# Layer-normed cross-attention, then a SiLU recurrence with output projection, both with residuals

A Trainium2 kernel in raw Bass, and a series of changes to it. Each change is traced through the code, then its result is given.

The kernel normalizes and projects 4096 tokens and 3202 context keys padded to 3328, then runs softmax attention in 32 units of one head pair and one 512-token block. A tail over 16 groups of 256 tokens adds the output projection to the residual, normalizes again and forms `u`, which the scalar engine stores step-major in `u_low` and token-major in `u_high`. The recurrence `v = silu(A(u + v))` runs over 256 chunks of 16 tokens at once, with 12 warm-up steps from zero; a test on the chunk ends sets `flag`, and a token-by-token fallback runs when the test fails. Final matmuls on split operands form the modulated result, and the vector engine adds it to the residual. Each engine has its own instruction stream in one `Block`, and hand-placed semaphores order every buffer in the shared arena and every PSUM bank.

## The inputs

The reference program's inputs, by name, type and shape:

~~~text
x: float32 [1, 4096, 512]
ctx_1024: float32 [1, 3202, 512]
itok_BxS2_4_31999: int32 [1, 3202]
ctxb_2048x64: float32 [1, 3202, 64]
L0_xattn_A: float32 [64, 64]
L0_xattn_Bmat: float32 [512, 64]
L0_xattn_Cmat: float32 [64, 512]
L0_xattn_W_in: float32 [512, 512]
L0_xattn_b_in: float32 [512]
L0_xattn_W_qkv: float32 [1536, 512]
L0_xattn_b_qkv: float32 [1536]
L0_xattn_W_o: float32 [512, 512]
L0_xattn_b_o: float32 [512]
L0_xattn_W_prog: float32 [512, 64]
L0_xattn_b_prog: float32 [512]
L0_xattn_g1: float32 [512]
L0_xattn_beta1: float32 [512]
L0_xattn_g2: float32 [512]
L0_xattn_beta2: float32 [512]
~~~

## The kernel

This version passes the check below. Parts that the changes do not touch are left out, as marked.

~~~python
from contextlib import ExitStack
import concourse.bass as bass
from concourse import mybir
F32 = mybir.dt.float32
F32R = mybir.dt.float32r
I32 = mybir.dt.int32
ALU = mybir.AluOpType
ACT = mybir.ActivationFunctionType
AX_X = mybir.AxisListType.X
P = 128
T = 4096
KEYS = 3202
NT = -(-KEYS // P)
KPAD = NT * P
H = 512
FC = H // P
NH = 8
HD = H // NH
SD = 64
EPS = 1e-5
SCALE = HD ** -0.5
GT = 2
GW = GT * P
X_G = T // GW
C_G = KPAD // GW
NG = X_G + C_G
X_SLOTS = 8
OG_SLOTS = 3
AHEAD = 5
LN_SLOTS = 6
QB = 512
QT = QB // P
PAIRS = NH // 2
BLOCKS = T // QB
UNITS = BLOCKS * PAIRS
NJ = NT // 2
PAD_SCORE = -2.0 ** 100
TAIL = 6 * QB
TAIL_N = KEYS - TAIL
NM = 6 * QT + 2
M_LEAD = 4
M_FIRST = NM + 2 * M_LEAD
def maxima_of(u, j):
    if u == 0:
        first, last = M_FIRST * j // NJ, M_FIRST * (j + 1) // NJ
    else:
        first = M_FIRST + 2 * (NJ * (u - 1) + j)
        last = first + 2
    return [(i // NM + 1, i % NM) for i in range(first, min(last, NM * (UNITS - 1)))]
def turn_step(u):
    return NJ - M_LEAD if u else NM * NJ // M_FIRST + 1
PAIR_ORDER = [2, 3, 0, 1]
K_PARTS = 4
A_TILES = [1, 5, 9, 13, 17, 21, 24]
B_TILES = [3, 7, 11, 15, 19]
P_TILES = [t for t in range(NT) if t not in A_TILES + B_TILES]
P_SUMS = len(P_TILES) + 1
PT_SLOTS = 6
def added(u, t):
    return u > 0 and t % 2 == 1
def tiles_added(u):
    return NJ * max(u - 1, 0)
LCH = 16
NCH = T // LCH
WARM = 12
SCAN_FROM = LCH - WARM
SCAN_TO = 2 * LCH - 1
TOL2 = 2.0 ** -38
MOD_LO = 96
def wait(eng, sem, value):
    if value > 0:
        eng.wait_ge(sem, value)
def projected(n):
    return 4 * (n + 1) if n < X_G else 4 * X_G + 6 * (n + 1 - X_G)
def x_slot(n):
    return n % X_SLOTS if n < NG - 1 else (NG - 1 - 4) % X_SLOTS
def x_before(n):
    return n - X_SLOTS if n < NG - 1 else n - 4
def x_turn(n):
    return sum(x_slot(m) == x_slot(n) for m in range(n + 1))
def unit(w):
    return w % BLOCKS, PAIR_ORDER[w // BLOCKS]
def k_slot(w):
    return PAIRS - 2 + w // BLOCKS % 2
def p_sum(u, t):
    return P_SUMS * u + P_TILES.index(t) + 1
def a_sum(u, t):
    return 16 * ((len(A_TILES) + 1) * (u // 2) + A_TILES.index(t) + 1)
def b_sum(u, t):
    return 16 * (len(B_TILES) * u + B_TILES.index(t) + 1)
def build(nc, x, ctx, ctxb, w_qkv_t, w_o_t, w_in, bmat, w_prog_t, a_t, cmat, cols, bo_rows, b_prog, out):
    es = ExitStack()
    with es:
        base = -(-nc.sbuf_base // 32) * 32
        es.enter_context(nc.sbuf_tensor("arena", [P, 53200], F32))
        def at(name, shape, offset, dt=F32):
            return nc.alloc_sbuf_tensor_at(name, shape, dt, offset=base + 4 * offset)
        def sem(name):
            return es.enter_context(nc.semaphore(name))
        q_scratch = nc.dram_tensor("q_scratch", [BLOCKS, 2, PAIRS, P, QB], F32).ap()
        k_scratch = nc.dram_tensor("k_scratch", [2, P, 2, KPAD], F32).ap()
        m_scratch = nc.dram_tensor("m_scratch", [2, 2, QB], F32).ap()
        r_scratch = nc.dram_tensor("r_scratch", [2, 2, QB], F32).ap()
        o_scratch = nc.dram_tensor("o_scratch", [BLOCKS, 2, PAIRS, P, QB], F32).ap()
        VV = PAIRS * 2 * KPAD
        RR = VV + NT * H
# ... lines 107 to 117 left out
        def xs(n):
            return x_slots[x_slot(n)]
        def wq(lo):
            return kk[:, 0, lo, 0:FC * H].rearrange("p (c n) -> p c n", c=FC)
        def q_stage(slot, lo):
            return kk[:, 1 + slot, lo, 0:FC * GW].rearrange("p (c k) -> p c k", c=FC)
        def n_part(slot, lo):
            return kk[:, :, lo, TAIL:KPAD] if slot else n0[:, lo]
# ... lines 126 to 180 left out
        def x1(d):
            return x1_first[:, GT * d:GT * (d + 1)] if d < 10 else x1_last[:, GT * (d - 10):GT * (d - 9)]
# ... lines 183 to 191 left out
        c_aug = at("c_aug", [SD + 1, H], RR + 7360)
        at_sb = at("at_sb", [P, SD], RR + 7872)
        mean = at("mean", [SD, 1], RR + 8000)
        flag_f = at("flag_f", [1, 2], RR + 8008)
        flag = at("flag", [1, 1], RR + 8016, I32)
        u_low, v_all = su[0:SD, 0:T], su[SD:2 * SD, 0:T]
        end1 = work[SD:2 * SD, 0:NCH]
        diff = work[SD:2 * SD, NCH:2 * NCH]
        ends = work[0:SD, 512:512 + NCH]
        bound = work[0:SD, 768:768 + NCH]
        excess = xn[0:SD, 0, 0:NCH]
        u_tokens = u_low.rearrange("p (k c) -> p c k", c=NCH)
        uv_steps = su[:, :].rearrange("p (k c) -> p k c", c=NCH)
        v_steps = v_all.rearrange("p (k c) -> p k c", c=NCH)
        v_seq = su_seq[SD:2 * SD, :]
        u_steps = u_high[SD:2 * SD, :].rearrange("p (c k) -> p k c", k=LCH)
        s_steps = s_all[0:SD, :].rearrange("p (c k) -> p k c", k=LCH)
        g1, be1, g2, be2, bq, bk, bv_, bin_ = (col[:, i, :] for i in range(8))
        ps = es.enter_context(nc.psum_tensor("ps", [P, 8, 512], F32))
# ... lines 211 to 227 left out
        added_a = [sem("added_a_0"), sem("added_a_1")]; added_b = sem("added_b"); added_p = sem("added_p"); sum_spread = sem("sum_spread")
        den_taken = sem("den_taken"); den8_loaded = sem("den8_loaded"); rden_ready = sem("rden_ready")
        rden_stored = sem("rden_stored"); rdenb_loaded = sem("rdenb_loaded"); o_taken = sem("o_taken"); o_scaled = sem("o_scaled")
        o_hi = sem("o_hi"); o_lo = sem("o_lo"); o_stored = sem("o_stored")
        wo_loaded = sem("wo_loaded"); bo_loaded = sem("bo_loaded"); wo_hi = sem("wo_hi"); wo_lo = sem("wo_lo")
        bvb_ready = sem("bvb_ready"); bo_mm = sem("bo_mm"); bo_ready = sem("bo_ready")
        og_loaded = [sem(f"og_loaded_{i}") for i in range(OG_SLOTS)]; x2_loaded = [sem("x2_loaded_0"), sem("x2_loaded_1")]
        xb_ready = sem("xb_ready"); y_done = sem("y_done"); x1_ready = sem("x1_ready")
        ln2_ready = sem("ln2_ready"); normed2 = sem("normed2"); n2_turned = sem("n2_turned"); n2t_ready = sem("n2t_ready")
        u_done = sem("u_done"); u_ready = sem("u_ready")
        mod_loaded = sem("mod_loaded"); cb_summed = sem("cb_summed"); mean_mm = sem("mean_mm"); mean_ready = sem("mean_ready")
        mod_mm = sem("mod_mm"); mod_ready = sem("mod_ready")
        c_cleared = sem("c_cleared"); c_hi = sem("c_hi"); c_ready = sem("c_ready")
        z_done = sem("z_done"); silu_done = sem("silu_done"); st_ready = sem("st_ready")
        u_low_ready = sem("u_low_ready"); v_cleared = sem("v_cleared"); v_started = sem("v_started"); seq_set = sem("seq_set"); seq_hi = sem("seq_hi"); seq_lo = sem("seq_lo"); cmp_step = sem("cmp_step"); sums_done = sem("sums_done"); flag_ready = sem("flag_ready"); tick = sem("tick")
        seq_z = sem("seq_z"); seq_silu = sem("seq_silu"); seq_st = sem("seq_st")
        s_hi = sem("s_hi"); s_lo = sem("s_lo"); f_done = sem("f_done"); f_added = sem("f_added"); stored = sem("stored")
        block = es.enter_context(nc.Block())
        def halves(ap):
            return ap.rearrange("p (c k) -> p c k", c=2)
        def scan_halves():
            return ((h, slice(h * NCH // 2, (h + 1) * NCH // 2)) for h in (0, 1))
        @block.sync
        def _(sp):
            def load_xs(n):
                wait(sp, turned, 2 * (x_before(n) + 1))
                src = x.rearrange("(g t p) f -> g p t f", p=P, t=GT)[n] if n < X_G \
                    else ctx.rearrange("(g t p) f -> g p t f", p=P, t=GT)[n - X_G]
                sp.dma_start(xs(n)[:, :, :], src).then_inc(xs_loaded[x_slot(n)], 16)
            def store_q(n):
                sp.wait_ge(q_ready, FC * (n + 1))
                b, half = n // 2, n % 2
                for lo in (0, 1):
                    sp.dma_start(q_scratch[b, lo].rearrange("c p k -> p c k")[:, :, half * GW:(half + 1) * GW],
                                 q_stage(n % 2, lo).bitcast(F32)).then_inc(q_stored[n % 2], 16)
            def load_qh(w):
                b, p = unit(w)
                sp.dma_start(qh[w % 3][:, :].bitcast(F32), q_scratch[b, 0, p]).then_inc(qh_loaded[w % 3], 16)
            def load_ql(w):
                b, p = unit(w)
                sp.dma_start(ql[w % 2][:, :].bitcast(F32), q_scratch[b, 1, p]).then_inc(ql_loaded[w % 2], 16)
            def store_k(g):
                for p in (0, 1):
                    sp.wait_ge(k_ready, FC * g + (p + 1))
                    keys = slice(g * GW, (g + 1) * GW)
                    sp.dma_start(k_scratch[p][:, :, keys], kk[:, p, :, keys].bitcast(F32)).then_inc(k_stored, 16)
            def spread_shift(w):
                sp.wait_ge(shift_ready, w + 1)
                sp.dma_start(m_scratch[w % 2], sh[w % 2][0:HD + 1:HD, :].bitcast(F32)).then_inc(sh_stored, 16)
                sp.wait_ge(sh_stored, 16 * w)
                wait(sp, shifted, tiles_added(w - 1))
                sp.dma_start(shb[w % 2][:, :, :], m_scratch[w % 2:w % 2 + 1].to_broadcast([P, 2, QB])).then_inc(shb_loaded, 16)
            def fold_den(u):
                sp.wait_ge(den_taken, u + 1)
                for h in (0, 1):
                    sp.dma_start(den8[HD * h:HD * (h + 1), :],
                                 den_sb[HD * h:HD * h + 1, :].rearrange("o (p j) -> o p j", j=8)).then_inc(den8_loaded, 16)
            def spread_rden(u):
                sp.wait_ge(rden_ready, u + 1)
                sp.dma_start(r_scratch[u % 2].rearrange("h (p j) -> (h p) j", j=8), rden8[:, :]).then_inc(rden_stored, 16)
                sp.wait_ge(rden_stored, 16 * (u + 1))
                wait(sp, o_scaled, u)
                for h in (0, 1):
                    sp.dma_start(rdenb[HD * h:HD * (h + 1), :], r_scratch[u % 2, h:h + 1].to_broadcast([HD, QB]))\
                        .then_inc(rdenb_loaded, 16)
            def load_k(pi, part):
                sp.wait_ge(k_stored, 32 * C_G)
                keys = slice(part * KPAD // K_PARTS, (part + 1) * KPAD // K_PARTS)
                sp.dma_start(kk[:, pi, :, keys].bitcast(F32), k_scratch[PAIR_ORDER[pi]][:, :, keys]).then_inc(k_loaded, 16)
# ... lines 297 to 327 left out
            def store_o(u):
                b, p = unit(u)
                sp.wait_ge(o_lo, u + 1)
                sp.dma_start(o_scratch[b].rearrange("l c p k -> c p l k")[p], ost[:, :, :].bitcast(F32)).then_inc(o_stored, 16)
            def load_og(d):
                for lo in (0, 1):
                    src = o_scratch[d // 2, lo].rearrange("c p k -> p c k")[:, :, (d % 2) * GW:(d % 2 + 1) * GW]
                    sp.dma_start(og[:, d % OG_SLOTS, lo].bitcast(F32), src).then_inc(og_loaded[d % OG_SLOTS], 16)
            def load_x2(d):
                sp.dma_start(xb[:, d % 2], x.rearrange("(g t p) f -> g p t f", p=P, t=GT)[d])\
                    .then_inc(x2_loaded[d % 2], 16)
# ... lines 339 to 369 left out
            for d in range(2, X_G):
# ... lines 371 to 377 left out
                if d == 8:
                    fold_den(UNITS - 1)
                if d == 7:
                    sp.dma_start(cb_sb[:, :, :], ctxb).then_inc(mod_loaded, 16)
                    sp.dma_start(wp_sb[:, :], w_prog_t).then_inc(mod_loaded, 16)
                    sp.dma_start(bp[:, :], b_prog).then_inc(mod_loaded, 16)
                    sp.dma_start(c_aug[0:SD, :], cmat).then_inc(mod_loaded, 16)
                    for half in (0, 1):
                        sp.dma_start(at_sb[half * SD:(half + 1) * SD, :], a_t).then_inc(mod_loaded, 16)
                if d == 11:
                    spread_rden(UNITS - 1)
                if d == 13:
                    store_o(UNITS - 1)
            for d in range(X_G):
                sp.wait_ge(f_added, GT * (d + 1))
                sp.dma_start(out.rearrange("(g t p) f -> g p t f", p=P, t=GT)[d],
                             x1(d)).then_inc(stored, 16)
            sp.wait_ge(stored, 16 * X_G)
        @block.gpsimd
        def _(pool):
# ... lines 398 to 407 left out
            nc.gpsimd.memset(ones_row[0:1, :].bitcast(F32), 1.0)
            nc.gpsimd.memset(ones_row[HD:HD + 1, :].bitcast(F32), 1.0).then_inc(ones_set, 1)
            pool.wait_ge(ones_set, 2)
            for w in (1, 2):
# ... lines 412 to 450 left out
            def add_b(u):
                acc = accp[u % 2]
                pool.wait_ge(added_b, 16 * len(B_TILES) * (u + 1))
                pool.wait_ge(added_p, P_SUMS * (u + 1) - 1)
                nc.gpsimd.tensor_tensor(acc[:, :], acc[:, :], accb[:, :], ALU.add).then_inc(added_p, 1)
            def send_sum(u):
                pool.wait_ge(added_p, P_SUMS * (u + 1))
                pool.wait_ge(added_a[u % 2], a_sum(u, A_TILES[-1]))
                nc.gpsimd.dma_start(acca[u % 2][:, :], accp[u % 2][:, :], accum_op=ALU.add).then_inc(added_a[u % 2], 16)
            def scale_o(u):
                pool.wait_ge(rdenb_loaded, 32 * (u + 1))
                pool.wait_ge(o_taken, u + 1)
                nc.gpsimd.tensor_tensor(oraw[:, :], oraw[:, :], rdenb[:, :], ALU.mult).then_inc(o_scaled, 1)
            def low_o(u):
                pool.wait_ge(o_hi, u + 1)
                nc.gpsimd.tensor_tensor(ost[:, 1], oraw[:, :], ost[:, 0].bitcast(F32), ALU.subtract).then_inc(o_lo, 1)
            def add_bias(d):
                pool.wait_ge(x2_loaded[d % 2], 16 * (d // 2 + 1))
                for t in range(GT):
                    ins = nc.gpsimd.tensor_tensor(xb[:, d % 2, t], xb[:, d % 2, t], bo[:, :], ALU.add)
                ins.then_inc(xb_ready, 1)
# ... lines 472 to 482 left out
                        low_o(u - 1)
                    if t == 23 and u == UNITS - 1:
                        pool.wait_ge(bo_ready, 1)
                        for d in (0, 1):
                            add_bias(d)
                add_b(u)
                send_sum(u)
            for d in range(2, X_G):
                add_bias(d)
                if d == 11:
                    scale_o(UNITS - 1)
                if d == 13:
                    low_o(UNITS - 1)
            for d in range(X_G):
                pool.wait_ge(s_hi, d + 1)
                nc.gpsimd.tensor_tensor(s1[SD:2 * SD, d % 2], s_all[0:SD, d * GW:(d + 1) * GW],
                                        s1[0:SD, d % 2].bitcast(F32), ALU.subtract).then_inc(s_lo, 1)
        @block.scalar
        def _(act):
            def norm(n):
                act.wait_ge(ln_ready, n + 1)
                for t in range(GT):
                    ins = nc.scalar.activation(xs(n)[:, t], xs(n)[:, t], ACT.Identity,
                                               bias=nmr1[:, n // 2 % 2, n % 2 * GT + t:n % 2 * GT + t + 1],
                                               scale=ya1[:, n // 2 % 2, n % 2 * GT + t:n % 2 * GT + t + 1])
                ins.then_inc(normed, 1)
            def high_n(n):
                if n > 1:
                    act.wait_ge(proj_done, projected(n - 2))
                for k in (0, 1):
                    act.wait_ge(turned, 2 * n + (k + 1))
                    nc.scalar.activation(n_part(n % 2, 0)[:, 2 * k:2 * k + 2], halves(ps[:, k, :]), ACT.Copy)\
                        .then_inc(n_hi, 1)
            def high_q(n, chunks):
                wait(act, q_stored[n % 2], 32 * (n // 2))
                if n == 0:
                    act.wait_ge(bias_ready, 1)
                for c in chunks:
                    act.wait_ge(proj_done, projected(n - 1) + (c + 1))
                    nc.scalar.activation(q_stage(n % 2, 0)[:, c], ps[:, 2 + c, 0:GW], ACT.Identity,
                                         bias=bqkv[:, 0, c:c + 1]).then_inc(q_hi, 1)
            def take_v(g, t):
                act.wait_ge(proj_done, projected(X_G + g - 1) + (1, 4)[t])
                nc.scalar.activation(v[:, GT * g + t], ps[:, 7, :], ACT.Copy).then_inc(v_ready, 1)
            def high_k(g, c):
                act.wait_ge(proj_done, projected(X_G + g - 1) + (2, 3, 5, 6)[c])
                nc.scalar.activation(kk[:, c, 0, g * GW:(g + 1) * GW], ps[:, 2 + c % 3, 0:GW], ACT.Identity,
                                     bias=bqkv[:, 1, c:c + 1]).then_inc(k_hi, 1)
            act.wait_ge(cols_loaded, 16)
            act.wait_ge(w_loaded[0], 16)
            for c in range(FC):
                nc.scalar.activation(wq(0)[:, c], w3[:, 0, c], ACT.Identity, scale=g1[:, c:c + 1]).then_inc(wq_hi, 1)
            norm(0)
            high_n(0)
            norm(1)
            for n in range(NG):
# ... lines 539 to 544 left out
                if n < X_G:
                    high_q(n, range(2 if n == 0 else 0, FC))
                    if 5 <= n < 13:
                        w, c = divmod(n - 5, FC)
                        act.wait_ge(w_scaled, n - 4)
                        nc.scalar.activation(wkv[:, w, 0, c], w3[:, w + 1, c], ACT.Copy).then_inc(wkv_hi, 1)
                else:
                    g = n - X_G
# ... lines 553 to 564 left out
            def shift(w):
                act.wait_ge(max_turned, w + 1)
                if w == 0:
                    act.wait_ge(ones_set, 3)
                nc.scalar.activation(sh[w % 2][0:HD + 1, :], ps[0:HD + 1, 7, :], ACT.Copy, scale=-1.0)\
                    .then_inc(shift_ready, 1)
            def exp_tile(u, t):
# ... lines 572 to 587 left out
                b = 2 * (t % 2)
                src = ps[:, b:b + 2, :].rearrange("p a k -> p (a k)")
                if t == NT - 1:
                    nc.scalar.activation(pt[n % PT_SLOTS][:, :], src, ACT.Exp, bias=pad[:, 0:1], scale=SCALE)\
                        .then_inc(exped, 1)
                else:
                    nc.scalar.activation(pt[n % PT_SLOTS][:, :], src, ACT.Exp, scale=SCALE).then_inc(exped, 1)
            def take_o(u):
                act.wait_ge(pv_done, NT * (u + 1))
                wait(act, o_lo, u)
                nc.scalar.activation(oraw[:, :], ps[:, 6, :], ACT.Copy).then_inc(o_taken, 1)
            def take_den(u):
                act.wait_ge(sum_spread, u + 1)
                wait(act, den8_loaded, 32 * u)
                nc.scalar.activation(den_sb[0:HD + 1, :], ps[0:HD + 1, 7, :], ACT.Copy).then_inc(den_taken, 1)
            def high_o(u):
                act.wait_ge(o_scaled, u + 1)
                wait(act, o_stored, 16 * u)
                nc.scalar.activation(ost[:, 0], oraw[:, :], ACT.Copy).then_inc(o_hi, 1)
            shift(0)
            for u in range(UNITS):
                for j in range(NJ):
                    exp_tile(u, 2 * j)
                    exp_tile(u, 2 * j + 1)
# ... lines 612 to 619 left out
                    if u == UNITS - 2 and j in (3, 5, 7, 9):
                        c = (j - 3) // 2
                        act.wait_ge(wo_loaded, 16)
                        nc.scalar.activation(wo_hl[:, 0, c], wo_raw[:, c], ACT.Copy).then_inc(wo_hi, 1)
            take_o(UNITS - 1)
            def norm2(d):
                act.wait_ge(ln2_ready, d + 1)
                wait(act, n2_turned, 2 * d)
                for t in range(GT):
                    ins = nc.scalar.activation(xn[:, t], x1(d)[:, t], ACT.Identity,
                                               bias=nmr[:, d % LN_SLOTS, t:t + 1], scale=ya[:, d % LN_SLOTS, t:t + 1])
                ins.then_inc(normed2, 1)
            def take_n2(d):
                wait(act, u_done, d // 2)
                for k in (0, 1):
                    act.wait_ge(n2_turned, 2 * d + (k + 1))
                    nc.scalar.activation(nt[:, d % 2, 2 * k:2 * k + 2], halves(ps[:, 4 + k, :]), ACT.Copy)\
                        .then_inc(n2t_ready, 1)
            def take_u(i):
                act.wait_ge(u_done, i + 1)
                for a in (0, 1):
                    d = 2 * i + a
                    ins = nc.scalar.activation(u_tokens[:, d * GW // LCH:(d + 1) * GW // LCH, :],
                                               ps[SD * a:SD * (a + 1), 6, 0:GW].rearrange("p (c k) -> p c k", k=LCH),
                                               ACT.Identity, bias=cu[a])
                ins.then_inc(u_low_ready, 1)
                for a in (0, 1):
                    d = 2 * i + a
                    ins = nc.scalar.activation(u_high[SD:2 * SD, d * GW:(d + 1) * GW], ps[SD * a:SD * (a + 1), 6, 0:GW],
                                               ACT.Identity, bias=cu[a])
                ins.then_inc(u_ready, 1)
            for d in range(X_G):
                norm2(d)
                if d > 0 and d % 2 == 0:
                    take_u(d // 2 - 1)
                take_n2(d)
                if d == 0:
                    take_den(UNITS - 1)
                if d == 5:
                    high_o(UNITS - 1)
                if d == 12:
                    act.wait_ge(v_cleared, 1)
                    nc.scalar.activation(v_steps[:, SCAN_FROM, :], v_steps[:, 0, :], ACT.Silu).then_inc(v_started, 1)
                if d == 13:
                    act.wait_ge(mod_ready, 1)
                    act.wait_ge(c_cleared, 1)
                    for rows in (slice(0, SD), slice(SD, 2 * SD)):
                        nc.scalar.activation(c1[rows, :], c_aug[0:SD, :], ACT.Copy)
                    nc.scalar.activation(c2[SD:SD + 1, :], c_aug[SD:SD + 1, :], ACT.Copy).then_inc(c_hi, 1)
            take_u(X_G // 2 - 1)
            for k in range(SCAN_FROM, SCAN_TO):
                if k == SCAN_TO - 1:
                    act.wait_ge(cmp_step, 2)
                for h, c in scan_halves():
                    act.wait_ge(z_done, 2 * (k - SCAN_FROM) + (h + 1))
                    z = ps[0:SD, h, 0:NCH // 2]
                    if k == LCH - 1:
                        n = min(c.stop + 1, NCH) - (c.start + 1)
                        nc.scalar.activation(v_steps[:, 0, c.start + 1:c.start + 1 + n], z[:, 0:n], ACT.Silu).then_inc(silu_done, 1)
                    else:
                        nc.scalar.activation(v_steps[:, (k + 1) % LCH, c], z, ACT.Silu).then_inc(silu_done, 1)
            def high_s(d):
                src = s_all[0:SD, d * GW:(d + 1) * GW]
                nc.scalar.activation(s1[0:SD, d % 2], src, ACT.Copy)
                return nc.scalar.activation(s2[0:SD, d % 2], src, ACT.Copy)
            act.wait_ge(st_ready, LCH)
            for d in (0, 1):
                high_s(d).then_inc(s_hi, 1)
            act.wait_ge(flag_ready, 1)
            good = act.value_load(flag[0:1, 0:1], min_val=0, max_val=1)
            with act.If(good == 0):
                nc.scalar.activation(su_seq[0:SD, :], u_high[SD:2 * SD, :], ACT.Copy).then_inc(seq_set, 1)
                with act.Fori(0, T - 1) as n:
                    act.wait_ge(seq_z, n + 1)
                    nc.scalar.activation(v_seq[:, bass.ds(n + 1, 1)], ps[0:SD, 0, 0:1], ACT.Silu).then_inc(seq_silu, 1)
                act.wait_ge(seq_st, 1)
                act.wait_ge(s_lo, 2)
                for d in (0, 1):
                    high_s(d).then_inc(seq_hi, 1)
            for d in range(2, X_G):
                act.wait_ge(f_done, GT * (d - 1))
                high_s(d).then_inc(s_hi, 1)
        @block.vector
        def _(dve):
            steps = [0]
            def link(ins):
                steps[0] += 1
                ins.then_inc(ln_step, 1)
                dve.wait_ge(ln_step, steps[0])
            def inverse_root(mv_, ve_, yi_, yb_, y, mean_rows, out, done, count):
                link(nc.vector.tensor_scalar(ve_, mv_, EPS, None, ALU.add))
# ... lines 711 to 720 left out
            def norm_stats(n, last):
                a = n % 2 * GT
                dve.wait_ge(xs_loaded[x_slot(n)], 16 * x_turn(n))
                for t in range(GT):
                    ins = nc.vector.bn_stats(stats1[:, a + t, :], xs(n)[:, t])
                if last:
                    link(ins)
            def norm_scale(first, last):
# ... lines 729 to 734 left out
                inverse_root(mv1[:, a:b, 1], ve1[:, a:b], yi1[:, a:b], yb1[:, a:b], ya1[:, slot, a:b],
                             mv1[:, a:b, 0], nmr1[:, slot, a:b], ln_ready, last + 1 - first)
            def layernorm(slot, src, done):
                for t in range(GT):
                    ins = nc.vector.bn_stats(stats[:, t, :], src(t))
                link(ins)
                for t in range(GT):
# ... lines 742 to 745 left out
            def low_n(n):
                for k in (0, 1):
                    dve.wait_ge(n_hi, 2 * n + (k + 1))
                    nc.vector.tensor_tensor(n_part(n % 2, 1)[:, 2 * k:2 * k + 2], halves(ps[:, k, :]),
                                            n_part(n % 2, 0)[:, 2 * k:2 * k + 2].bitcast(F32),
                                            ALU.subtract).then_inc(n_ready, 1)
            def low_q(n, chunks):
                for c in chunks:
                    dve.wait_ge(q_hi, FC * n + (c + 1))
                    nc.vector.scalar_tensor_tensor(out=q_stage(n % 2, 1)[:, c], in0=ps[:, 2 + c, 0:GW],
                                                   scalar=bqkv[:, 0, c:c + 1],
                                                   in1=q_stage(n % 2, 0)[:, c].bitcast(F32),
                                                   op0=ALU.add, op1=ALU.subtract).then_inc(q_ready, 1)
            def low_k(g):
                for c in range(FC):
                    dve.wait_ge(k_hi, FC * g + (c + 1))
                    nc.vector.scalar_tensor_tensor(out=kk[:, c, 1, g * GW:(g + 1) * GW], in0=ps[:, 2 + c % 3, 0:GW],
                                                   scalar=bqkv[:, 1, c:c + 1],
                                                   in1=kk[:, c, 0, g * GW:(g + 1) * GW].bitcast(F32),
                                                   op0=ALU.add, op1=ALU.subtract).then_inc(k_ready, 1)
            def take_max(w, m, i):
# ... lines 767 to 770 left out
                if m < NM - 2:
                    nc.vector.tensor_reduce(mx_part[:, m % QT, :, m // QT], src, AX_X, ALU.max).then_inc(max_taken, 1)
                else:
                    a = 2 * (m - (NM - 2))
# ... lines 775 to 777 left out
            def row_max(w):
                dve.wait_ge(max_taken, NM * (w + 1))
                wait(dve, max_turned, w)
                nc.vector.tensor_reduce(mxp[:, :, 0:HD + 1:HD], mx_part[:, :, :, :], AX_X, ALU.max).then_inc(max_ready, 1)
            dve.wait_ge(cols_loaded, 16)
            norm_stats(0, False)
# ... lines 784 to 834 left out
            def add_shift(u, t):
                b = 2 * (t % 2)
                if t == 1:
                    dve.wait_ge(shb_loaded, 16 * u)
                dve.wait_ge(scored, NT * u + t)
                nc.vector.tensor_tensor(ps[:, b:b + 2, :], ps[:, b:b + 2, :], shb[u % 2][:, :, :], ALU.add)\
                    .then_inc(shifted, 1)
            def invert(u):
                dve.wait_ge(den8_loaded, 32 * (u + 1))
                wait(dve, rden_stored, 16 * u)
                nc.vector.reciprocal(rden8[:, :], den8[:, :]).then_inc(rden_ready, 1)
            def low_wo(c):
                dve.wait_ge(wo_hi, c + 1)
                nc.vector.tensor_tensor(wo_hl[:, 1, c], wo_raw[:, c], wo_hl[:, 0, c].bitcast(F32), ALU.subtract)\
                    .then_inc(wo_lo, 1)
# ... lines 850 to 873 left out
            def add_x(d):
                dve.wait_ge(xb_ready, d + 1)
                for t in range(GT):
                    dve.wait_ge(y_done, GT * d + (t + 1))
                    nc.vector.tensor_tensor(x1(d)[:, t, :], ps[:, 2 + t, :], xb[:, d % 2, t], ALU.add)\
                        .then_inc(x1_ready, 1)
            def norm2_scale(d):
                dve.wait_ge(x1_ready, GT * (d + 1))
                wait(dve, normed2, d - LN_SLOTS + 1)
                layernorm(d % LN_SLOTS, lambda t: x1(d)[:, t, :], ln2_ready)
            add_x(0)
            for d in range(X_G):
# ... lines 886 to 894 left out
                if d == 10:
                    dve.wait_ge(mod_loaded, 16 * 6)
                    nc.vector.memset(c2[SD:MOD_LO + 1].bitcast(F32), 0.0)
                    nc.vector.memset(s2[SD:MOD_LO + 1].bitcast(F32), 1.0).then_inc(c_cleared, 1)
                    nc.vector.tensor_reduce(cb_sum[:, :], cb_sb[:, :, :].rearrange("p t s -> p s t"), AX_X, ALU.add)\
                        .then_inc(cb_summed, 1)
                if d == 12:
                    dve.wait_ge(mean_mm, 1)
                    nc.vector.tensor_scalar(mean[:, :], ps[0:SD, 7, 0:1], 1.0 / KEYS, None, ALU.mult)\
                        .then_inc(mean_ready, 1)
                if d == 12:
                    nc.vector.memset(v_steps[:, 0, :], 0.0).then_inc(v_cleared, 1)
                if d == 14:
                    dve.wait_ge(mod_mm, 1)
                    nc.vector.tensor_tensor(c_aug[SD:SD + 1, :], ps[0:1, 7, :], bp[:, :], ALU.add).then_inc(mod_ready, 1)
            dve.wait_ge(c_hi, 1)
            nc.vector.tensor_tensor(c2[0:SD], c_aug[0:SD, :], c1[0:SD].bitcast(F32), ALU.subtract)
            nc.vector.tensor_tensor(c2[MOD_LO:MOD_LO + 1], c_aug[SD:SD + 1, :], c2[SD:SD + 1].bitcast(F32),
                                    ALU.subtract).then_inc(c_ready, 1)
            dve.wait_ge(u_ready, X_G // 2)
            dve.wait_ge(silu_done, 2 * (WARM - 1))
            nc.vector.tensor_copy(end1, v_steps[:, LCH - 1, :]).then_inc(cmp_step, 1)
            nc.vector.tensor_tensor(ends, v_steps[:, LCH - 1, :], u_steps[:, LCH - 1, :], ALU.add).then_inc(cmp_step, 1)
            dve.wait_ge(cmp_step, 2)
            nc.vector.scalar_tensor_tensor(out=bound, in0=ends, scalar=-TOL2, in1=ends,
                                           op0=ALU.mult, op1=ALU.mult).then_inc(cmp_step, 1)
            for k in range(LCH):
                dve.wait_ge(silu_done, 2 * (WARM + k))
                if k == LCH - 1:
                    nc.vector.tensor_tensor(diff, v_steps[:, k, :], end1, ALU.subtract).then_inc(cmp_step, 1)
                nc.vector.tensor_tensor(s_steps[:, k, :], v_steps[:, k, :], u_steps[:, k, :], ALU.add).then_inc(st_ready, 1)
            dve.wait_ge(cmp_step, 4)
            nc.vector.tensor_tensor(excess, diff, diff, ALU.mult).then_inc(cmp_step, 1)
            dve.wait_ge(sums_done, 1)
            nc.vector.tensor_reduce(flag_f[:, 0:1], ps[0:1, 2, 0:NCH], AX_X, ALU.max).then_inc(cmp_step, 1)
            dve.wait_ge(cmp_step, 6)
            nc.vector.tensor_scalar(flag[:, :], flag_f[:, 0:1], 0.0, None, ALU.is_le).then_inc(flag_ready, 1)
            dve.wait_ge(flag_ready, 1)
            good = dve.value_load(flag[0:1, 0:1], min_val=0, max_val=1)
            with dve.If(good == 0):
                nc.vector.memset(v_seq[:, 0:1], 0.0).then_inc(seq_set, 1)
                dve.wait_ge(seq_silu, T - 1)
                dve.wait_ge(s_lo, 2)
                nc.vector.tensor_tensor(s_all[0:SD, :], v_seq, u_high[SD:2 * SD, :], ALU.add).then_inc(seq_st, 1)
                dve.wait_ge(seq_st, 1)
                for d in (0, 1):
                    dve.wait_ge(seq_hi, d + 1)
                    nc.vector.tensor_tensor(s1[SD:2 * SD, d], s_all[0:SD, d * GW:(d + 1) * GW],
                                            s1[0:SD, d].bitcast(F32), ALU.subtract).then_inc(seq_lo, 1)
            for d in range(X_G):
                for t in range(GT):
                    dve.wait_ge(f_done, GT * d + (t + 1))
                    nc.vector.tensor_tensor(x1(d)[:, t, :], ps[:, 4 + 2 * (d % 2) + t, :],
                                            x1(d)[:, t, :], ALU.add).then_inc(f_added, 1)
        @block.tensor
        def _(pe):
            mm = nc.tensor.matmul
            PASSES = [(k, a, b) for k in range(FC) for a, b in ((0, 0), (0, 1), (1, 0))]
            def turn(n):
                pe.wait_ge(normed, n + 1)
                wait(pe, n_ready, 2 * n)
                for c in range(FC):
                    for t in range(GT):
                        ins = nc.tensor.transpose(ps[:, c // 2, (c % 2) * GW + t * P:(c % 2) * GW + (t + 1) * P],
                                                  xs(n)[:, t, c * P:(c + 1) * P], ident[:, :])
                    if c % 2:
                        ins.then_inc(turned, 1)
            def bias(w, columns):
                pe.wait_ge(w_loaded[w], 16)
                for m in columns:
# ... lines 965 to 977 left out
            def project_v(n, t):
                g = n - X_G
                wait(pe, v_ready, GT * g + t)
                for i, (k, a, b) in enumerate(PASSES):
                    ins = mm(ps[:, 7, :], n_part(n % 2, a)[:, k, t * P:(t + 1) * P], wkv[:, 1, b, k],
                             start=(i == 0), stop=(i == len(PASSES) - 1))
                ins.then_inc(proj_done, 1)
# ... lines 985 to 1013 left out
            def turn_max(w):
                pe.wait_ge(max_ready, w + 1)
                wait(pe, den_taken, w - 1)
                for q in range(QT):
                    ins = nc.tensor.transpose(ps[0:HD + 1, 7, q * P:(q + 1) * P], mxp[:, q, :], ident[:, :])
                ins.then_inc(max_turned, 1)
# ... lines 1020 to 1081 left out
            def open_tile(u, t):
                if t == 0:
                    pe.wait_ge(qh_loaded[u % 3], 16 * (u // 3 + 1))
                    pe.wait_ge(ql_loaded[u % 2], 16 * (u // 2 + 1))
                wait(pe, exped, NT * u + t - 1)
            def shift_scores(u, t, first):
                if t == 0:
                    pe.wait_ge(shift_ready, u + 1)
                for h, r in enumerate(rows):
                    ins = mm(ps[:, 2 * (t % 2) + h, :], ones_row[r, :], sh[u % 2][r, :], start=first, stop=not first)
                if not first:
                    ins.then_inc(scored, 1)
# ... lines 1094 to 1170 left out
            def project(d, t):
# ... lines 1172 to 1174 left out
                for i, (k, a, b) in enumerate(PASSES):
                    ins = mm(ps[:, 2 + t, :], og[:, d % OG_SLOTS, a, k, rows], wo_hl[:, b, k],
                             start=(i == 0), stop=(i == len(PASSES) - 1))
                ins.then_inc(y_done, 1)
            def turn2(d):
                pe.wait_ge(normed2, d + 1)
                wait(pe, n2t_ready, 2 * d)
                for c in range(FC):
                    for t in range(GT):
                        ins = nc.tensor.transpose(ps[:, 4 + c // 2, (c % 2) * GW + t * P:(c % 2) * GW + (t + 1) * P],
                                                  xn[:, t, c * P:(c + 1) * P], ident[:, :])
                    if c % 2:
                        ins.then_inc(n2_turned, 1)
            def finish(i):
                pe.wait_ge(n2t_ready, 4 * (i + 1))
                wait(pe, u_ready, i)
                if i == 0:
                    pe.wait_ge(o_taken, UNITS)
                for k in range(FC):
                    for a in (0, 1):
                        ins = mm(ps[SD * a:SD * (a + 1), 6, 0:GW], w_u[:, k, :], nt[:, a, k],
                                 start=(k == 0), stop=(k == FC - 1))
                ins.then_inc(u_done, 1)
# ... lines 1198 to 1202 left out
            for d in range(X_G):
# ... lines 1204 to 1212 left out
                if d == 6:
                    pe.wait_ge(cb_summed, 1)
                    pe.wait_ge(den_taken, UNITS)
                    mm(ps[0:SD, 7, 0:1], cb_sum[:, :], ones[:, 0:1], start=True, stop=True).then_inc(mean_mm, 1)
                if d == 8:
                    pe.wait_ge(mean_ready, 1)
                    mm(ps[0:1, 7, :], mean[:, :], wp_sb[:, :], start=True, stop=True).then_inc(mod_mm, 1)
            finish(X_G // 2 - 1)
            pe.wait_ge(mod_loaded, 16 * 6)
            pe.wait_ge(u_low_ready, X_G // 2)
            pe.wait_ge(v_started, 1)
            for k in range(SCAN_FROM, SCAN_TO):
                for h, c in scan_halves():
                    wait(pe, silu_done, 2 * (k - 1 - SCAN_FROM) + (h + 1))
                    mm(ps[0:SD, h, 0:NCH // 2], at_sb[:, :], uv_steps[:, k % LCH, c], start=True, stop=True)\
                        .then_inc(z_done, 1)
            pe.wait_ge(cmp_step, 3)
            mm(ps[0:1, 2, 0:NCH], ones[0:SD, 0:1], bound, start=True, stop=False)
            pe.wait_ge(cmp_step, 5)
            pe.wait_ge(cmp_step, 3)
            mm(ps[0:1, 2, 0:NCH], ones[0:SD, 0:1], excess, start=False, stop=True).then_inc(sums_done, 1)
            pe.wait_ge(flag_ready, 1)
            good = pe.value_load(flag[0:1, 0:1], min_val=0, max_val=1)
            with pe.If(good == 0):
                pe.wait_ge(seq_set, 2)
                mm(ps[0:SD, 0, 0:1], at_sb[:, :], su_seq[:, 0:1], start=True, stop=True).then_inc(seq_z, 1)
                with pe.Fori(1, T - 1) as n:
                    pe.wait_ge(seq_silu, n)
                    pe.sem_inc(tick, 1)
                    mm(ps[0:SD, 0, 0:1], at_sb[:, :], su_seq[:, bass.ds(n, 1)], start=True, stop=True)\
                        .then_inc(seq_z, 1)
                pe.wait_ge(seq_lo, 2)
            pe.wait_ge(c_ready, 1)
            for d in range(X_G):
                pe.wait_ge(s_lo, d + 1)
                for t in range(GT):
                    wait(pe, f_added, GT * (d - 2) + (t + 1))
                    b = 4 + 2 * (d % 2) + t
                    mm(ps[:, b, :], s1[:, d % 2, t * P:(t + 1) * P], c1[:, :], start=True, stop=False)
                    mm(ps[:, b, :], s2[0:MOD_LO + 1, d % 2, t * P:(t + 1) * P], c2[0:MOD_LO + 1, :], start=False, stop=True)\
                        .then_inc(f_done, 1)
def kernel(**inputs):
    import numpy as np
# ... lines 1256 to 1258 left out
    def column(a):
        return a.reshape(FC, P).T
    def padded(a):
        return np.concatenate([a, np.zeros((KPAD - KEYS, a.shape[1]), a.dtype)], axis=0)
# ... lines 1263 to 1281 left out
    args = [nc.dram_tensor(k, list(a.shape), mybir.dt.from_np(a.dtype), kind="ExternalInput").ap()
            for k, a in arrays.items()]
    out = nc.dram_tensor("out", [T, H], F32, kind="ExternalOutput").ap()
# ... lines 1285 to 1288 left out
~~~

## The check

Each version is built for the chip and then run in the instruction-level simulator with its race detector on. The run must end, and the outputs must be finite and agree with the reference within bounds. A version can fail by a data race (a PSUM bank conflict among them), a semaphore race, a deadlock, NaN or inf, wrong values, a read of memory that it has not written, or a refusal by the build. The simulator fills memory that was never written with NaN and refuses most reads of bytes that still belong to an earlier tile.

## Change 1, to the kernel above

~~~diff
--- before.py
+++ after.py
@@ -384,7 +384,7 @@
                     sp.dma_start(c_aug[0:SD, :], cmat).then_inc(mod_loaded, 16)
                     for half in (0, 1):
                         sp.dma_start(at_sb[half * SD:(half + 1) * SD, :], a_t).then_inc(mod_loaded, 16)
-                if d == 11:
+                if d == 9:
                     spread_rden(UNITS - 1)
                 if d == 13:
                     store_o(UNITS - 1)
@@ -489,9 +489,9 @@
                 send_sum(u)
             for d in range(2, X_G):
                 add_bias(d)
-                if d == 11:
+                if d == 10:
                     scale_o(UNITS - 1)
-                if d == 13:
+                if d == 12:
                     low_o(UNITS - 1)
             for d in range(X_G):
                 pool.wait_ge(s_hi, d + 1)
@@ -598,8 +598,8 @@
                 nc.scalar.activation(oraw[:, :], ps[:, 6, :], ACT.Copy).then_inc(o_taken, 1)
             def take_den(u):
                 act.wait_ge(sum_spread, u + 1)
-                wait(act, den8_loaded, 32 * u)
-                nc.scalar.activation(den_sb[0:HD + 1, :], ps[0:HD + 1, 7, :], ACT.Copy).then_inc(den_taken, 1)
+                wait(act, den8_loaded, 64 * u)
+                nc.scalar.activation(den_sb[0:97, 0:QB // 2], ps[0:97, 7, 0:QB // 2], ACT.Copy).then_inc(den_taken, 1)
             def high_o(u):
                 act.wait_ge(o_scaled, u + 1)
                 wait(act, o_stored, 16 * u)
~~~

The change issues `spread_rden`, `scale_o` and `low_o` for the last unit at earlier steps, and makes `take_den` copy 97 rows of half the columns and wait for 64 per unit. Two things are to be checked: whether `den8_loaded` reaches `64 * u` before each `take_den(u)`, and whether every `den_sb` element that `fold_den` loads has been written for that unit.

`fold_den` issues two DMAs, one for each `h in (0, 1)`, and each carries `.then_inc(den8_loaded, 16)`, so one unit adds 32. The new line `wait(act, den8_loaded, 64 * u)` asks for 0 at unit 0, which `wait` skips, and for 64 at unit 1, when `fold_den(0)` has supplied 32. The count is short, and `take_den(1)` would park. Something earlier is met first.

`take_den(0)` passes its empty wait and copies `ps[0:97, 7, 0:QB // 2]`, which fills columns 0 to 255 of `den_sb`. It raises `den_taken` to 1, and that is all `fold_den(0)` waits for. The DMA then takes `den_sb[HD * h:HD * h + 1, :]`, rows 0 and 64, and `rearrange("o (p j) -> o p j", j=8)` spreads each row over 64 partitions of 8 values, which is 512 columns.

Both rows lie inside the 97 copied, but columns 256 to 511 were not written for unit 0. The load reads arena bytes that do not hold `den_sb` data, before unit 1 can stall and long before the moved last-unit calls.

Verdict: it reads memory that it has not written, or goes out of bounds.

Result: the version read memory that it had not written, or went out of bounds.

~~~text
RuntimeError: Attempt to read data for sbuf tensor den_sb_82 (id: 40) accessed memory that's potentially conflicting with
  - kk_49 (line 97, 
~~~

## Change 2, to the kernel above

~~~diff
--- before.py
+++ after.py
@@ -239,7 +239,7 @@
         mod_mm = sem("mod_mm"); mod_ready = sem("mod_ready")
         c_cleared = sem("c_cleared"); c_hi = sem("c_hi"); c_ready = sem("c_ready")
         z_done = sem("z_done"); silu_done = sem("silu_done"); st_ready = sem("st_ready")
-        u_low_ready = sem("u_low_ready"); v_cleared = sem("v_cleared"); v_started = sem("v_started"); seq_set = sem("seq_set"); seq_hi = sem("seq_hi"); seq_lo = sem("seq_lo"); cmp_step = sem("cmp_step"); sums_done = sem("sums_done"); flag_ready = sem("flag_ready"); tick = sem("tick")
+        v_cleared = sem("v_cleared"); v_started = sem("v_started"); seq_set = sem("seq_set"); seq_hi = sem("seq_hi"); seq_lo = sem("seq_lo"); cmp_step = sem("cmp_step"); sums_done = sem("sums_done"); flag_ready = sem("flag_ready"); tick = sem("tick")
         seq_z = sem("seq_z"); seq_silu = sem("seq_silu"); seq_st = sem("seq_st")
         s_hi = sem("s_hi"); s_lo = sem("s_lo"); f_done = sem("f_done"); f_added = sem("f_added"); stored = sem("stored")
         block = es.enter_context(nc.Block())
@@ -639,14 +639,10 @@
                 act.wait_ge(u_done, i + 1)
                 for a in (0, 1):
                     d = 2 * i + a
-                    ins = nc.scalar.activation(u_tokens[:, d * GW // LCH:(d + 1) * GW // LCH, :],
-                                               ps[SD * a:SD * (a + 1), 6, 0:GW].rearrange("p (c k) -> p c k", k=LCH),
-                                               ACT.Identity, bias=cu[a])
-                ins.then_inc(u_low_ready, 1)
-                for a in (0, 1):
-                    d = 2 * i + a
-                    ins = nc.scalar.activation(u_high[SD:2 * SD, d * GW:(d + 1) * GW], ps[SD * a:SD * (a + 1), 6, 0:GW],
-                                               ACT.Identity, bias=cu[a])
+                    src = ps[SD * a:SD * (a + 1), 6, 0:GW]
+                    nc.scalar.activation(u_tokens[:, d * GW // LCH:(d + 1) * GW // LCH, :],
+                                         src.rearrange("p (c k) -> p c k", k=LCH), ACT.Identity, bias=cu[a])
+                    ins = nc.scalar.activation(u_high[SD:2 * SD, d * GW:(d + 1) * GW], src, ACT.Identity, bias=cu[a])
                 ins.then_inc(u_ready, 1)
             for d in range(X_G):
                 norm2(d)
@@ -669,7 +665,7 @@
             take_u(X_G // 2 - 1)
             for k in range(SCAN_FROM, SCAN_TO):
                 if k == SCAN_TO - 1:
-                    act.wait_ge(cmp_step, 2)
+                    act.wait_ge(cmp_step, 1)
                 for h, c in scan_halves():
                     act.wait_ge(z_done, 2 * (k - SCAN_FROM) + (h + 1))
                     z = ps[0:SD, h, 0:NCH // 2]
@@ -911,7 +907,6 @@
             nc.vector.tensor_tensor(c2[0:SD], c_aug[0:SD, :], c1[0:SD].bitcast(F32), ALU.subtract)
             nc.vector.tensor_tensor(c2[MOD_LO:MOD_LO + 1], c_aug[SD:SD + 1, :], c2[SD:SD + 1].bitcast(F32),
                                     ALU.subtract).then_inc(c_ready, 1)
-            dve.wait_ge(u_ready, X_G // 2)
             dve.wait_ge(silu_done, 2 * (WARM - 1))
             nc.vector.tensor_copy(end1, v_steps[:, LCH - 1, :]).then_inc(cmp_step, 1)
             nc.vector.tensor_tensor(ends, v_steps[:, LCH - 1, :], u_steps[:, LCH - 1, :], ALU.add).then_inc(cmp_step, 1)
@@ -1219,7 +1214,7 @@
                     mm(ps[0:1, 7, :], mean[:, :], wp_sb[:, :], start=True, stop=True).then_inc(mod_mm, 1)
             finish(X_G // 2 - 1)
             pe.wait_ge(mod_loaded, 16 * 6)
-            pe.wait_ge(u_low_ready, X_G // 2)
+            pe.wait_ge(u_ready, X_G // 2)
             pe.wait_ge(v_started, 1)
             for k in range(SCAN_FROM, SCAN_TO):
                 for h, c in scan_halves():
~~~

The change merges the two loops of `take_u` under `u_ready`, moves that wait from the vector to the tensor engine, and lowers a `cmp_step` wait to 1. Two things are to be checked: whether the `silu_done` wait orders the `u_high` writes before `ends` reads `u_steps`, and whether both reads of `v_steps[:, LCH - 1, :]` finish before its overwrite.

After the merge, the last activation of each `take_u` writes `u_high` and raises `u_ready`. The tensor engine waits for `X_G // 2`, which is 8, before its first scan matmul. Every scan `Silu` waits on `z_done` from such a matmul, and `silu_done` at `2 * (WARM - 1)`, which is 22, counts both halves of `k` from 4 to 14. The `u_high` writes are therefore complete before `ends` reads `u_steps`, without the vector engine's own wait.

`v_steps[:, LCH - 1, :]` is step block 15 of `su`. The vector engine reads it twice before it is overwritten: the copy into `end1` raises `cmp_step` to 1, and the addition into `ends` raises it to 2. The overwrite comes at `k == SCAN_TO - 1`, which is 30, because `(k + 1) % LCH` is then 15.

Before that write the scalar engine now waits for `cmp_step` at 1, which reports only the copy. Its other wait, `z_done` at 53 for the first half, comes from matmuls that wait on the scalar engine's own `silu_done`. Neither covers the second read, so the write into `su` races with the addition into `ends`.

Verdict: it fails with a data race.

Result: the version failed with a data race.

~~~text
RaceCondition: Single-core race (core 0)
WRITE(su_109) without proper synchronization with prior op READ(su_109) which is DVE instruction #2114, but this WRITE is only synchronized with DVE instructions through #2113.
Prior Instruction I-12901 : DVE TensorTensor out=[dt.float32@work_113_set+512:[[1024, 64], [1, 256]]] in=[dt.float32@su_109_set+265984:[[4096, 64], [1, 256]], dt.float32@u_high_115_set+262159:[[4096, 64], [16, 256]]] op=AluOpType.add  update:S[cmp_step]++1
Current Instruction I-8530 : ACT Activation wait:S[z_done]>=53 out=[dt.float32@su_109_set+265984:[[4096, 64], [1, 128]]] in=[dt.float32@ps_set:[[4096, 64], [1, 128]], 0, 1, 0] func=ActivationFunctionType.Silu  update:S[silu_done]++1
~~~

## Change 3, to the kernel above

~~~diff
--- before.py
+++ after.py
@@ -911,7 +911,6 @@
             nc.vector.tensor_tensor(c2[0:SD], c_aug[0:SD, :], c1[0:SD].bitcast(F32), ALU.subtract)
             nc.vector.tensor_tensor(c2[MOD_LO:MOD_LO + 1], c_aug[SD:SD + 1, :], c2[SD:SD + 1].bitcast(F32),
                                     ALU.subtract).then_inc(c_ready, 1)
-            dve.wait_ge(u_ready, X_G // 2)
             dve.wait_ge(silu_done, 2 * (WARM - 1))
             nc.vector.tensor_copy(end1, v_steps[:, LCH - 1, :]).then_inc(cmp_step, 1)
             nc.vector.tensor_tensor(ends, v_steps[:, LCH - 1, :], u_steps[:, LCH - 1, :], ALU.add).then_inc(cmp_step, 1)
@@ -1219,7 +1218,7 @@
                     mm(ps[0:1, 7, :], mean[:, :], wp_sb[:, :], start=True, stop=True).then_inc(mod_mm, 1)
             finish(X_G // 2 - 1)
             pe.wait_ge(mod_loaded, 16 * 6)
-            pe.wait_ge(u_low_ready, X_G // 2)
+            pe.wait_ge(u_ready, X_G // 2)
             pe.wait_ge(v_started, 1)
             for k in range(SCAN_FROM, SCAN_TO):
                 for h, c in scan_halves():
~~~

The change removes the vector engine's wait on `u_ready` and makes the tensor engine wait on `u_ready` instead of `u_low_ready` before the scan. Two things are to be checked: whether the chain through `z_done` and `silu_done` orders the `u_high` writes before the vector engine reads `u_steps`, and whether `u_ready` covers the `u_tokens` writes that the scan matmuls read.

The last activation of `take_u`'s second loop raises `u_ready`, once per call. Seven calls in the `d` loop and `take_u(X_G // 2 - 1)` after it make 8. The tensor engine's `pe.wait_ge(u_ready, X_G // 2)` needs exactly 8, and stands before the first scan matmul, so every `z_done` increment follows the last `u_high` write. Each scan `Silu` waits on `z_done`, and the vector engine waits for `silu_done` at 22 before `ends`. The later additions into `s_steps` wait for 24 up to 54. All its reads of `u_steps` therefore lie behind the `u_high` writes.

The `u_tokens` activations of a call stand before its `u_high` activations in the same program. The Trainium skill, on "PSUM — Partial Sum Buffer", calls the ScalarE queue strict FIFO and says that an increment attached to an engine instruction fires on its completion. A count of 8 thus covers all `u_tokens` writes too.

The new wait can be met: `take_u(7)` needs `u_done` at 8, and `finish(X_G // 2 - 1)` raises that count ahead of the wait.

Verdict: it passes the check.

Result: the version passed the check.

## Change 4, on top of change 3

~~~diff
--- before.py
+++ after.py
@@ -239,7 +239,7 @@
         mod_mm = sem("mod_mm"); mod_ready = sem("mod_ready")
         c_cleared = sem("c_cleared"); c_hi = sem("c_hi"); c_ready = sem("c_ready")
         z_done = sem("z_done"); silu_done = sem("silu_done"); st_ready = sem("st_ready")
-        u_low_ready = sem("u_low_ready"); v_cleared = sem("v_cleared"); v_started = sem("v_started"); seq_set = sem("seq_set"); seq_hi = sem("seq_hi"); seq_lo = sem("seq_lo"); cmp_step = sem("cmp_step"); sums_done = sem("sums_done"); flag_ready = sem("flag_ready"); tick = sem("tick")
+        v_cleared = sem("v_cleared"); v_started = sem("v_started"); seq_set = sem("seq_set"); seq_hi = sem("seq_hi"); seq_lo = sem("seq_lo"); cmp_step = sem("cmp_step"); sums_done = sem("sums_done"); flag_ready = sem("flag_ready"); tick = sem("tick")
         seq_z = sem("seq_z"); seq_silu = sem("seq_silu"); seq_st = sem("seq_st")
         s_hi = sem("s_hi"); s_lo = sem("s_lo"); f_done = sem("f_done"); f_added = sem("f_added"); stored = sem("stored")
         block = es.enter_context(nc.Block())
@@ -639,14 +639,10 @@
                 act.wait_ge(u_done, i + 1)
                 for a in (0, 1):
                     d = 2 * i + a
-                    ins = nc.scalar.activation(u_tokens[:, d * GW // LCH:(d + 1) * GW // LCH, :],
-                                               ps[SD * a:SD * (a + 1), 6, 0:GW].rearrange("p (c k) -> p c k", k=LCH),
-                                               ACT.Identity, bias=cu[a])
-                ins.then_inc(u_low_ready, 1)
-                for a in (0, 1):
-                    d = 2 * i + a
-                    ins = nc.scalar.activation(u_high[SD:2 * SD, d * GW:(d + 1) * GW], ps[SD * a:SD * (a + 1), 6, 0:GW],
-                                               ACT.Identity, bias=cu[a])
+                    src = ps[SD * a:SD * (a + 1), 6, 0:GW]
+                    nc.scalar.activation(u_tokens[:, d * GW // LCH:(d + 1) * GW // LCH, :],
+                                         src.rearrange("p (c k) -> p c k", k=LCH), ACT.Identity, bias=cu[a])
+                    ins = nc.scalar.activation(u_high[SD:2 * SD, d * GW:(d + 1) * GW], src, ACT.Identity, bias=cu[a])
                 ins.then_inc(u_ready, 1)
             for d in range(X_G):
                 norm2(d)
~~~

The change merges the two loops of `take_u` into one, with a single `u_ready` increment, and deletes the `u_low_ready` semaphore. Two things are to be checked: whether `u_ready` at `X_G // 2` covers every `u_tokens` and `u_high` write that later engines read, and whether each `u_ready` increment follows all reads of bank 6 that the next `finish` overwrites.

Each `take_u` now issues four activations: `u_tokens` and `u_high` for `a = 0`, then both for `a = 1`. After the loop `ins` is the `u_high` activation of `a = 1`, and it carries `ins.then_inc(u_ready, 1)`. The Trainium skill, on "PSUM — Partial Sum Buffer", says that the ScalarE queue is strict FIFO and that such an increment fires on completion, so one increment stands for all four writes. `take_u(0)` to `take_u(7)` raise `u_ready` to 8.

The tensor engine already waits for `u_ready` at `X_G // 2` in the version it starts from, so the scan matmuls see every `u_tokens` column. The vector engine reads `u_steps` only after `silu_done` at 22; those `Silu` activations wait on `z_done` from matmuls behind that same wait, so the `u_high` writes precede it.

All four activations read `ps[SD * a:SD * (a + 1), 6, 0:GW]`. The overwrite is in `finish(i)`, which has `wait(pe, u_ready, i)`: call `i` starts only after `take_u(i - 1)` has completed its last read. The deleted `u_low_ready` has no printed wait left.

Verdict: it passes the check.

Result: the version passed the check.

## Change 5, to the kernel above

~~~diff
--- before.py
+++ after.py
@@ -911,7 +911,6 @@
             nc.vector.tensor_tensor(c2[0:SD], c_aug[0:SD, :], c1[0:SD].bitcast(F32), ALU.subtract)
             nc.vector.tensor_tensor(c2[MOD_LO:MOD_LO + 1], c_aug[SD:SD + 1, :], c2[SD:SD + 1].bitcast(F32),
                                     ALU.subtract).then_inc(c_ready, 1)
-            dve.wait_ge(u_ready, X_G // 2)
             dve.wait_ge(silu_done, 2 * (WARM - 1))
             nc.vector.tensor_copy(end1, v_steps[:, LCH - 1, :]).then_inc(cmp_step, 1)
             nc.vector.tensor_tensor(ends, v_steps[:, LCH - 1, :], u_steps[:, LCH - 1, :], ALU.add).then_inc(cmp_step, 1)
~~~

The change removes the vector engine's wait on `u_ready` ahead of the `end1` and `ends` computations. Two things are to be checked: whether the `silu_done` wait of `2 * (WARM - 1)` orders the last `u_high` writes of `take_u` before `ends` reads `u_steps`, and whether the later additions into `s_steps` are likewise ordered after those writes.

The tensor engine still waits on `u_low_ready`, which `take_u` raises before its `u_high` activations, so `z_done` alone says nothing about the last `u_high` writes. What counts is where `silu_done` is raised. Its increments sit on the `Silu` activations of the loop `for k in range(SCAN_FROM, SCAN_TO)`, and in the scalar engine's program that loop stands after `take_u(X_G // 2 - 1)`.

The Trainium skill, on "PSUM — Partial Sum Buffer", states that the ScalarE queue is strict FIFO and that an increment attached to an engine instruction fires on its completion. A `silu_done` of `2 * (WARM - 1)`, which is 22, means that both halves of `k` from 4 to 14 have completed. All 16 `u_high` activations stand ahead of them in that queue, so `ends` reads finished `u_steps`. Block 15 of `v_steps`, written at `k = 14`, is covered by the same count.

The additions into `s_steps` wait for `silu_done` at `2 * (WARM + k)`, from 24 to 54. The scan issues 27 steps of two halves, 54 increments, so each wait can be met, and each lies behind the same writes.

Verdict: it passes the check.

Result: the version passed the check.
